# A change to a kernel

A Trainium2 kernel in raw Bass. Each change is traced through the code before it is run; then its result is given, and at the end why.

## The inputs

From the reference program:

~~~python
kernel_name = 'mk_audio_tower_d2_tok_audfeat256_r4_0ecc2e'
~~~

The reference program's inputs, by name, type and shape:

~~~text
x: float32 [8, 4, 750]
L0_tok_conv_w: float32 [9, 4, 4, 3]
L0_tok_conv_b: float32 [9, 4]
L0_tok_bn_gamma: float32 [9, 4]
L0_tok_bn_beta: float32 [9, 4]
L0_tok_bn_mean: float32 [9, 4]
L0_tok_bn_var: float32 [9, 4]
L0_tok_out_w: float32 [64, 4, 1]
L0_tok_out_b: float32 [64]
L0_attn_Q: float32 [8, 32, 64]
L0_attn_K: float32 [8, 32, 64]
L0_attn_VO: float32 [8, 64, 64]
L0_ffn_gate_w: float32 [64, 8]
L0_ffn_gate_b: float32 [8]
L0_ffn_w1: float32 [8, 64, 256]
L0_ffn_b1: float32 [8, 256]
L0_ffn_w2: float32 [8, 256, 64]
L0_ffn_b2: float32 [8, 64]
L1_attn_pos_phases: float32 [4096, 32]
L1_attn_window_deltas: float32 [5]
L1_attn_mc_w: float32 [64, 64]
L1_attn_mc_b: float32 [64]
L1_attn_hop_w1: float32 [96, 64]
L1_attn_hop_b1: float32 [64]
L1_attn_hop_w2: float32 [64, 132]
L1_attn_hop_b2: float32 [132]
L1_attn_cpe_w: float32 [64, 32]
L1_attn_cpe_b: float32 [32]
L1_attn_ve_w: float32 [64, 64]
L1_attn_ve_b: float32 [64]
L1_attn_kce_w: float32 [64, 64]
L1_attn_kce_b: float32 [64]
L1_attn_ksk_w1: float32 [128, 64]
L1_attn_ksk_b1: float32 [64]
L1_attn_ksk_w2: float32 [64, 32]
L1_attn_ksk_b2: float32 [32]
L1_attn_sg_w1: float32 [64, 32]
L1_attn_sg_b1: float32 [32]
L1_attn_sg_w2: float32 [32, 1]
L1_attn_sg_b2: float32 [1]
L1_attn_ln_g: float32 [64]
L1_attn_ln_b: float32 [64]
L1_attn_out_w: float32 [64, 64]
L1_attn_out_b: float32 [64]
L1_ffn_router_w1: float32 [64, 32]
L1_ffn_router_b1: float32 [32]
L1_ffn_router_w2: float32 [32, 6]
L1_ffn_router_b2: float32 [6]
L1_ffn_expert_w1: float32 [6, 64, 64]
L1_ffn_expert_b1: float32 [6, 64]
L1_ffn_expert_w2: float32 [6, 64, 64]
L1_ffn_expert_b2: float32 [6, 64]
L1_ffn_expert_w3: float32 [6, 64, 64]
L1_ffn_expert_b3: float32 [6, 64]
~~~

## The kernel

This version passes the check below. Parts that the changes do not touch are left out, as marked.

~~~python
from contextlib import ExitStack
import concourse.bass as bass
import numpy as np
from concourse import mybir
F32 = mybir.dt.float32
BF16 = mybir.dt.bfloat16
U32 = mybir.dt.uint32
ALU = mybir.AluOpType
ACT = mybir.ActivationFunctionType
AX = mybir.AxisListType.X
B, CIN, L, D = 8, 4, 750, 64
NP, NJ, R = 4, 6, 125
NT, NG = NP * NJ, NP * NJ * 2
HALF = L // 2
# ... lines 15 to 35 left out
NBIAS = 861
def build(nc, t, out):
    with ExitStack() as ctx:
# ... lines 39 to 56 left out
        bias = sb("bias", [128, NBIAS])
# ... lines 58 to 60 left out
        big = sb("big", [128, 2])
# ... lines 62 to 65 left out
        W, at = {}, 0
# ... lines 67 to 75 left out
        ASIZE = 37660
        arena = sb("arena", [128, ASIZE])
        def view(at, shape, dt=F32, parts=128):
            n = int(np.prod(shape))
            w = n if dt != BF16 else (n + 1) // 2
            assert at + w <= ASIZE, (at, shape)
            v = arena[0:parts, at:at + w]
            if dt != F32:
                v = v.bitcast(dt)
            if len(shape) > 1:
                dims = [f"d{i}" for i in range(len(shape))]
                v = v.rearrange(f"p ({' '.join(dims)}) -> p {' '.join(dims)}", **dict(zip(dims[1:], shape[1:])))
            return v, at + w
        Fw, at = view(0, [NB * KT, 160], parts=96)
        Wout1, at = view(at, [NS * B, D], parts=97)
        Wout = Wout1[0:96]
        P4, at = view(at, [256], parts=4)
        W96, at = view(at, [256], parts=96)
        xc1, at = view(at, [SEG], parts=97)
        xc = xc1[0:96]
        xs, at = view(at, [SEG], parts=96)
        xr, at = view(at, [SEG], parts=96)
        bmask, at = view(at, [B], parts=96)
        m24, at = view(at, [NS * B], parts=96)
        R4, at = view(at, [96], parts=4)
        bn, at = view(at, [3, NB], parts=96)
        ppt, at = view(at, [NJ * R], parts=PP)
        phases, at = view(at, [NJ * PP + WN], parts=R)
        ppx, at = view(at, [NJ, PP], parts=R)
        qload, at = view(at, [2, 2, 192])
        voload, at = view(at, [2, 4, D])
        early = [("hop1b", 128), ("kskb", 128), ("kcet", 128), ("kce", 64), ("kb1", 1), ("kceb", 1)]
        wearly, at = view(at, [sum(n for _, n in early)])
# ... lines 109 to 115 left out
        assert at <= ASIZE - 3 * 768
        PPF = sb("PPF", [128, L])
        QH, at = view(0, [B, 2, L])
        KH, at = view(at, [B, 2, L])
        CT, at = view(at, [2, 4, L])
        PR, at = view(at, [4, 2, 2 * THIRD], parts=R)
        NS_, at = view(at, [3, THIRD], BF16)
        MX, at = view(at, [2, 2, 4], parts=R)
        M1, at = view(at, [2, 4], parts=R)
        MR, at = view(at, [2, 4], parts=R)
        NM, at = view(at, [2, 64], BF16, parts=R)
        MT, at = view(at, [2, 126], BF16, parts=12)
        RD, at = view(at, [2, 4], parts=R)
        OT, at = view(at, [8, D], parts=R)
        OC, at = view(at, [2, 8, D + 1], parts=R)
        RC, at = view(at, [2, 8], parts=R)
        OR, at = view(at, [D], parts=R)
        XSQ, at = view(at, [NJ, D], parts=R)
        lnb, at = view(at, [4, NJ], parts=R)
        LG, at = view(at, [NJ, E0], parts=R)
        LD, at = view(at, [NJ, E0], parts=R)
        EQ, at = view(at, [NJ, E0], parts=R)
        OH, at = view(at, [NJ, E0], parts=R)
        SO, at = view(at, [NJ + 1, E0], parts=R)
        PX, at = view(at, [NJ, E0], parts=R)
        r1, at = view(at, [9, NJ], parts=R)
        w1p, at = view(0, [4, F0])
        w2e, at = view(at, [E0, 2, D])
        XB, at = view(at, [4, 8, 128])
        XBT, at = view(at, [4, 2 * CH])
        HM, at = view(at, [2, 2, 2, 2 * CH])
        YT, at = view(at, [4, 2 * CH])
        msk = SQ[:, 0, :]
        mski = msk.bitcast(U32)
        assert at <= ASIZE - 3 * 768
        HG, at = view(0, [2 * L])
        KG, at = view(at, [2 * L])
        SG, at = view(at, [2 * L])
        CX, at = view(at, [2 * L])
        CV1 = at + NJ * 256
        CV, at = view(at, [3 * NJ, 2, 2, D], parts=R)
        TC1 = at + 2 * NJ * 128
        CS0 = at
        TC, at = view(at, [6 * NJ, PH, PP], parts=R)
        TK1 = at + NJ * 128
        TK, at = view(at, [3 * NJ, 2, 2, PP], parts=R)
        SC1 = at + 2 * NJ * 128
        SC, at = view(at, [6 * NJ, PH, PP], parts=R)
        SK1 = at + NJ * 128
        SK, at = view(at, [3 * NJ, 2, 2, PP], parts=R)
        both = 6 * NJ * PH * PP + 3 * NJ * 4 * PP
        CS = arena[0:R, CS0:CS0 + 2 * both].rearrange("r (i n p) -> r i n p", i=2, p=PP)
        KS = arena[0:R, CS0 + 6 * NJ * PH * PP:CS0 + 6 * NJ * PH * PP + 2 * both]\
# ... lines 169 to 171 left out
        QF, at = view(at, [8, 2 * R])
        PT, at = view(at, [4, 4, PH, PP], parts=R)
        UV, at = view(at, [2, 4, PP], parts=R)
        UT, at = view(at, [4, 4, PP], parts=R)
        SM, at = view(at, [4, 2, 2, R], parts=R)
        ST, at = view(at, [2, NJ, 2, D])
        WS, at = view(at, [NG * PH], parts=R)
        WA, at = view(at, [4, NG * PH], parts=R)
        WE, at = view(at, [2 * NJ * PH, WN], parts=R)
        WX, at = view(at, [2 * NJ * PH, WN], parts=R)
        GA, at = view(at, [6, NG], parts=R)
        hdl, at = view(at, [WN], parts=R)
        WG, at = view(at, [NJ, 10], parts=R)
        pos1, at = view(at, [L])
        assert at <= ASIZE - 3 * 768, at
# ... lines 187 to 193 stand in the diff
        SEL, at = view(at, [3, 2, D])
        ramp, at = view(at, [6])
        b3r, at = view(at, [2, D])
        GP, at = view(at, [2, 2 * NJ, D], parts=R)
        RH, at = view(at, [2, L])
        GL, at = view(at, [2 * NJ, E1], parts=R)
        GE, at = view(at, [2 * NJ, E1], parts=R)
        GO, at = view(at, [2 * NJ, E1], parts=R)
        GC, at = view(at, [2 * NJ, E1], parts=R)
        GW, at = view(at, [2 * NJ, E1], parts=R)
# ... lines 204 to 209 stand in the diff
                S[n] = ctx.enter_context(nc.semaphore(n))
        sem(*[f"bank_full{i}" for i in range(8)], *[f"bank_free{i}" for i in range(8)])
        sem(*[f"{what}{k}" for k in range(4) for what in ("centred", "squared", "variance", "normed")])
        sem("dve_chain", "act_chain", "pool_chain", "rstd0")
        sem("zeroed", "dma_conv", "dma_weights", "consts", "w96", "conv_w", "bn_var", "bn_rstd",
            "conv_x", "vo_ready", "xbuf_zero",
            "ppt", "ppf", "trig_r", "trig_done")
# ... lines 217 to 223 stand in the diff
            "route1", "route1_ex", "route1_pad", "select", "shift_rows", "out_bias", "out_scaled", "stored")
        gathered = [S["gathered0"], S["gathered1"], S["gathered2"], S["gathered3"]]
# ... lines 226 to 244 stand in the diff
            return slice(NJ * (p % 3), NJ * (p % 3) + NJ)
        def held2(p):
            return slice(2 * NJ * (p % 3), 2 * NJ * (p % 3) + 2 * NJ)
        def phases_of(p, heads, keys):
            return (heads[:, held2(p)].rearrange("r g h p -> r (g h p)"),
# ... lines 250 to 255 left out
        for i in range(NB):
            mm = [(2, 0, 0, SEG, 0)]
            for tap, shift in ((1, 2 ** i), (0, 2 ** (i + 1))):
                q, r = divmod(shift, SEG)
                if q < NS:
                    mm.append((tap, q, r, SEG, 0))
                if q + 1 < NS and r:
                    mm.append((tap, q + 1, 0, r, SEG - r))
            taps.append(mm)
        mx, im, pos, sums, kept, sl, sx, tx, sy = (r1[:, i, :] for i in range(9))
        steps1 = [(p, th, ep) for p in range(NP) for th in range(2) for ep in range(3)]
# ... lines 267 to 270 left out
        todo = [("step", k) for k in range(len(steps1) + 3)]
# ... lines 272 to 275 left out
        for x in range(NT + 16):
            p, k = divmod(x, NJ)
            if x < NT:
                events.append(("features", x))
            if x < NT and k in (0, 2):
                events.append(("chunk", 3 * p + 1 + k // 2))
            if 1 <= x <= NT:
                events.append(("masked", x - 1))
            if 2 <= x < NT + 2:
                events.append(("retrieved", x - 2))
# ... lines 286 to 289 left out
            if p + 2 < NP:
                events.append([("gathered", p + 2), ("centre", 1, p + 2), ("variance", 1, p + 2),
                               ("normalize", 1, p + 2), ("transpose", 1, p + 2), ("mean", p + 2)][k])
            for p in range(NP):
                for n, name in enumerate((("centre", 2), ("variance", 2), ("normalize", 2), ("transpose", 2),
                                          ("product", 0), ("centre", 3), ("variance", 3), ("transpose", 3))):
                    if norm_at[p][n] == x:
                        events.append((*name, p))
            for p in range(NP):
                if 0 <= x - gate_at[p] <= 3:
                    events.append((("router", "logit", "weighed", "gates")[x - gate_at[p]], p))
            if x == ROOM:
                events.append(("room", 0))
            for _ in range(PER if x >= FIRST else 0):
                k = todo[0][1]
                if x > gate_at[steps1[min(k, len(steps1) - 1)][0]] + 3:
                    events.append(todo.pop(0))
# ... lines 307 to 310 left out
        for b in range(B):
            if b:
                lns.append((2, b - 1))
            if b == 1:
                lns += [(1, 3), (1, 3 + NP)]
        lns.append((2, B - 1))
# ... lines 317 to 375 left out
        before = [("proj", 0, 0, qk, th, a) for th in range(2) for qk in range(2) for a in range(2)]
# ... lines 377 to 379 left out
        after = [("out", b, j, h) for j in range(4, NJ) for h in range(2)]
# ... lines 381 to 391 left out
        def ring_emptied(eng, job):
            k = ring_at[job]
            eng.wait_ge(ring_free[k % RB], k // RB + 1)
# ... lines 395 to 451 left out
        def _(pe):
# ... lines 453 to 527 left out
            for k in range(len(jobs) - 8, len(jobs)):
                pe.wait_ge(free[k % 8], k // 8 + 1)
            def ring(job):
# ... lines 531 to 535 left out
                if kind == "proj":
                    _, p, g, qk, th, a = job
# ... lines 538 to 544 left out
                elif kind == "score":
                    _, q, i = job
# ... lines 547 to 563 left out
                elif kind == "xt":
                    _, k_, b, h = job
# ... lines 566 to 584 left out
                elif kind == "pos":
                    b = job[1]
                    pe.wait_ge(S["onehot"], b + 1)
# ... lines 588 to 680 left out
            pe.wait_ge(S["w_late"], 16 * 3)
# ... lines 682 to 722 left out
            def hidden(p):
                for h in range(2):
                    emptied(pe, ("xt", 1, p, h))
                for th in range(2):
                    cols = slice(p * L + th * HALF, p * L + (th + 1) * HALF)
                    own = slice(p % 2 * L + th * HALF, p % 2 * L + (th + 1) * HALF)
                    for name, w in (("hop", W["hop1"]), ("sg", W["sg1"])):
                        ps, done = take(pe, (name, p, th))
                        pe.matmul(ps[0:w.shape[1], 0:HALF], w, XT[:, cols], start=True, stop=True).then_inc(done, 1)
# ... lines 732 to 735 left out
                    pe.matmul(ps[:, 0:HALF], W["ksm"], CX[:, own], start=False, stop=True).then_inc(done, 1)
# ... lines 737 to 751 left out
            def gate_sums(p):
                pe.wait_ge(S["gate"], p + 1)
                for name, m in (("gcum", triu), ("gtot", ones)):
                    ps, done = take(pe, (name, p))
                    pe.matmul(ps[0:R, 0:2 * NJ], m[0:R, 0:R], GA[:, 0, 2 * NJ * p:2 * NJ * (p + 1)],
                              start=True, stop=True).then_inc(done, 1)
            def features(x):
# ... lines 759 to 762 left out
                for a in range(2):
                    ps, done = take(pe, ("qf", x, a))
                    pe.transpose(ps[:, 0:R], QQ[:, g + a, :], ident[0:R, 0:R])
                    pe.transpose(ps[:, R:2 * R], FF[:, g + a, :], ident[0:R, 0:R]).then_inc(done, 1)
            def masked(x):
                p, j = divmod(x, NJ)
                g = 2 * NJ * (p % 3) + 2 * j
                for k in range(2):
                    ps, done = take(pe, ("sm", x, k))
                    for a in range(2):
                        if k == 0:
                            emptied(pe, ("qf", x, a))
# ... lines 775 to 777 left out
                if j < NJ - 1:
                    ps, done = take(pe, ("state", x))
# ... lines 780 to 784 left out
            def retrieved(x):
                p, j = divmod(x, NJ)
                g = 2 * NJ * (p % 3) + 2 * j
                emptied(pe, ("sm", x, 0))
                emptied(pe, ("sm", x, 1))
                if j:
                    pe.wait_ge(S["state"], p * (NJ - 1) + j)
                ps, done = take(pe, ("ret", x))
# ... lines 793 to 800 left out
            def product(p):
                pe.wait_ge(S["out_scaled"], 1)
                for h in range(2):
                    emptied(pe, ("xt", 2, p, h))
                for h in range(2):
                    ps, done = take(pe, ("product", p, h))
                    for n in range(3):
                        c = p * L + (3 * h + n) * R
# ... lines 809 to 811 left out
            def router(p):
                if p == 0:
                    pe.wait_ge(S["w_late"], 16 * 11)
                for th in range(2):
                    emptied(pe, ("xt", 3, p, th))
                for th in range(2):
                    cols = slice(p * L + th * HALF, p * L + (th + 1) * HALF)
                    ps, done = take(pe, ("rh", p, th))
                    pe.matmul(ps[0:64, 0:HALF], W["rw1"], XT[:, cols], start=True, stop=True).then_inc(done, 1)
            def logit(p):
                for th in range(2):
                    emptied(pe, ("rh", p, th))
                ps, done = take(pe, ("lg", p))
# ... lines 825 to 828 left out
            def gates(p):
                if p == 0:
                    pe.wait_ge(S["select"], 1)
                pe.wait_ge(S["route1_pad"], p + 1)
                for th in range(2):
                    ps, done = take(pe, ("gt", p, th))
                    for n in range(3):
                        j = 3 * th + n
                        last = pe.transpose(ps[:, n * R:(n + 1) * R],
# ... lines 838 to 843 stand in the diff
                for a in range(2):
                    r = slice(64 * a, 64 * a + 64)
                    ps, done = take(pe, ("l1", k, a))
                    pe.matmul(ps[:, 0:HALF], e1w[r, ep, :], XT[r, cols], start=True, stop=True,
                              tile_position=(64 * a, 0)).then_inc(done, 1)
            def gate_spread(k):
                p, th, ep = steps1[k]
                emptied(pe, ("gt", p, th))
                for a in range(2):
                    r = slice(64 * a, 64 * a + 64)
                    ps, done = take(pe, ("gate", k, a))
                    pe.matmul(ps[:, 0:HALF], SEL[r, ep].rearrange("r e d -> r (e d)"),
                              GT[r, p % 2, th * HALF:(th + 1) * HALF], start=True, stop=True,
                              tile_position=(64 * a, 0)).then_inc(done, 1)
            def layer2(k):
                ep = steps1[k][2]
                for a in range(2):
                    emptied(pe, ("l1", k, a))
                    ps, done = take(pe, ("l2", k, a))
                    pe.matmul(ps[:, 0:HALF], e2w[:, ep, :], H1[(2 * k + a) % 4], start=True, stop=True)\
# ... lines 864 to 869 stand in the diff
                ps, done = take(pe, ("l3", n))
                for a in range(2):
                    pe.matmul(ps[64 * a:64 * a + 64, 0:HALF], b3r[:, a, :], GT[:, p % 2, th * HALF:(th + 1) * HALF],
                              start=True, stop=False, tile_position=(0, 64 * a))
                for ep in range(3):
                    for a in range(2):
                        last = pe.matmul(ps[64 * a:64 * a + 64, 0:HALF], e3w[:, ep, :], H2[6 * (n % 2) + 2 * ep + a],
                                         start=False, stop=(ep == 2), tile_position=(0, 64 * a))
                last.then_inc(done, 1)
            def turned(n):
                emptied(pe, ("l3", n))
                ps, done = take(pe, ("yt", n))
# ... lines 882 to 885 left out
            ps, done = take(pe, "out_bias")
            pe.matmul(ps[0:R, 0:128], QF[:, 0, 0:R], W["outw"], start=True, stop=True).then_inc(done, 1)
            for event in events:
# ... lines 889 to 902 left out
                elif kind == "retrieved":
                    retrieved(x)
                elif kind == "product":
                    product(event[2])
                elif kind == "router":
# ... lines 908 to 913 stand in the diff
                    if x < len(steps1):
                        layer1(x)
                    if 1 <= x <= len(steps1):
                        gate_spread(x - 1)
                        layer2(x - 1)
# ... lines 919 to 923 left out
        def _(sp):
# ... lines 925 to 956 left out
            sp.dma_start(w1p[0:64], t["L0_ffn_w1"][0:4].rearrange("e d f -> d e f")).then_inc(S["w_late"], 16)
            sp.dma_start(w1p[64:128], t["L0_ffn_w1"][4:8].rearrange("e d f -> d e f")).then_inc(S["w_late"], 16)
            sp.dma_start(w2e.rearrange("f e h d -> f (e h) d"),
                         t["L0_ffn_w2"].rearrange("e (h f) d -> f (e h) d", h=2)).then_inc(S["w_late"], 16)
            sp.wait_ge(S["scattered"], 16 * NG)
# ... lines 962 to 965 left out
            for e in range(4):
                emptied(sp, ("yb", e, 0))
                emptied(sp, ("yb", e, 1))
                sp.dma_start(ybuf[2 * e * ROWS:2 * (e + 1) * ROWS].rearrange("(r c) d -> r (c d)", r=128),
                             XB[:, e].rearrange("r c x -> r (c x)")).then_inc(S["y_stored"], 16)
            sp.wait_ge(S["late_zero"], 1)
            for a in range(2):
                r = slice(64 * a, 64 * a + 64)
                w2, w3 = (t["L1_ffn_expert_w" + str(n)].rearrange("(ep e) d h -> e d ep h", e=2) for n in (2, 3))
                sp.dma_start(e1w[r].rearrange("d ep (e h) -> d (ep e) h", e=2),
                             t["L1_ffn_expert_w1"].rearrange("e d h -> d e h")).then_inc(S["w_late"], 16)
                sp.dma_start(e2w[r, :, 64 * a:64 * a + 64], w2[a]).then_inc(S["w_late"], 16)
                sp.dma_start(e3w[r], w3[a]).then_inc(S["w_late"], 16)
                sp.dma_start(b3r[64 * a:64 * a + E1, a, :], t["L1_ffn_expert_b3"]).then_inc(S["w_late"], 16)
            for n in range(2 * NP):
                p, th = divmod(n, 2)
                emptied(sp, ("yt", n))
# ... lines 983 to 987 left out
        def _(pool):
            n_ = [0]
            def link(ins):
                n_[0] += 1
                ins.then_inc(S["pool_chain"], 1)
                pool.wait_ge(S["pool_chain"], n_[0])
# ... lines 994 to 1047 left out
            for h in range(2):
                pool.wait_ge(full[jobs[("xt", 0, 0, h)] % 8], jobs[("xt", 0, 0, h)] // 8 + 1)
            values_ready(0)
            for job in order:
# ... lines 1052 to 1067 left out
                elif kind == "sum":
                    _, b, j = job
# ... lines 1070 to 1093 left out
                elif kind == "choose":
                    b = job[1]
                    pool.wait_ge(S["onehot"], b + 1)
# ... lines 1097 to 1105 left out
                elif kind == "slots":
                    b = job[1]
                    tiles = slice(NJ * b, NJ * b + NJ)
# ... lines 1109 to 1119 left out
                elif kind == "scatter":
                    _, b, j = job
                    p, a = b % NP, b // NP
                    g = b * NJ + j
                    pool.indirect_dma_start(out=xbuf, out_offset=bass.IndirectOffsetOnAxis(ap=slot_in[:, g:g + 1],
                                                                                           axis=0),
                                            in_=XN[:, p, j, a, :], in_offset=None, bounds_check=E0 * ROWS - 1,
                                            oob_is_err=False).then_inc(S["scattered"], 16)
            pool.memset(big[:, 0:1], 1.0e4).then_inc(S["big"], 1)
            pool.memset(big[:, 1:2], -1.0e4).then_inc(S["big"], 1)
# ... lines 1130 to 1137 left out
            pool.iota(out=pos1, pattern=[[1, L]], base=1, channel_multiplier=0,
# ... lines 1139 to 1147 left out
            for event in events:
                kind, x = event[0:2]
                if kind == "weights":
                    g = slice(2 * NJ * x, 2 * NJ * (x + 1))
# ... lines 1152 to 1156 left out
                elif kind == "room":
                    k = jobs[("ao", NT - 1)]
                    pool.wait_ge(full[k % 8], k // 8 + 1)
                    pool.memset(b3r, 0.0)
                    pool.memset(e2w, 0.0).then_inc(S["late_zero"], 1)
                    link(pool.memset(GP, 0.0))
                    for n in range(4):
                        link(pool.iota(out=ramp[32 * n:32 * n + 32, :], pattern=[[1, 6]], base=0,
# ... lines 1165 to 1170 stand in the diff
                ps, done = filled(act, ("conv", i))
                if i == 0:
                    act.wait_ge(S["w96"], 1)
                act.activation(xr, ps[0:96, 0:SEG], ACT.Relu, bias=W96[:, PAR + i:PAR + i + 1]).then_inc(done, 1)
                if i == 4:
                    for qk in range(2):
                        for a in range(2):
                            ps, done = filled(act, ("qkp", qk, a))
                            act.wait_ge(S["zeroed"], 1)
                            act.activation(qkp[:, a, qk, :], ps[:, 0:256], ACT.Copy).then_inc(done, 1)
                if i == 5:
                    ps, done = filled(act, "kcet")
                    act.activation(W["kcet"][0:64, 0:64], ps[0:64, 0:64], ACT.Copy)
                    act.activation(W["kcet"][0:64, 64:128], ps[0:64, 0:64], ACT.Copy).then_inc(done, 1)
                    ps2, done2 = filled(act, "kb")
                    act.activation(W["kb"], ps2[:, 0:1], ACT.Identity, bias=W["kb1"]).then_inc(done2, 1)
                    for h in range(2):
                        ps, done = filled(act, ("ppt", h))
                        act.activation(ppt[:, h * HALF:(h + 1) * HALF], ps[0:PP, 0:HALF], ACT.Copy)\
                           .then_inc(done, 1)
                if i == 6:
                    ps, done = filled(act, "ksm")
                    for a in range(2):
                        r = slice(64 * a, 64 * a + 64)
                        last = act.activation(W["ksm"][r, 64 * a:64 * a + 64], ps[r, 0:64], ACT.Copy)
                    last.then_inc(done, 1)
                    for h in range(2):
                        ps, done = filled(act, ("ppf", h))
                        act.activation(PPF[:, h * HALF:(h + 1) * HALF], ps[:, 0:HALF], ACT.Identity, bias=W["hopb"])\
                           .then_inc(done, 1)
            for n, (half, s) in enumerate(halves):
                if n % 2:
                    ps, done = filled(act, ("h0", half, s))
                    act.activation(H[:, :, 2 * s + half].rearrange("r p a d -> r a p d"),
                                   ps[0:R, :].rearrange("r (a p d) -> r a p d", a=2, p=NP), ACT.Copy).then_inc(done, 1)
# ... lines 1206 to 1213 left out
            def to_xt(k, p):
                for h in range(2):
                    ps, done = filled(act, ("xt", k, p, h))
                    act.activation(XT[:, p * L + h * HALF:p * L + (h + 1) * HALF], ps[:, 0:HALF], ACT.Copy)\
# ... lines 1218 to 1222 left out
            act.activation(trig[:, 0, :], trig[:, 0, :], ACT.Sin, bias=halfpi[0:R, :], scale=-1.0)\
               .then_inc(S["trig_done"], 1)
            to_xt(0, 0)
            def projected(job):
                _, p, g, qk, th, a = job
                k = ring_at[job]
                act.wait_ge(S["ring_full"], k + 1)
                act.activation((QH if qk == 0 else KH)[:, p + NP * a, g, th * HALF:(th + 1) * HALF],
                               ring_bank[k % RB][:, 0:HALF], ACT.Copy,
# ... lines 1232 to 1239 left out
            def ctx_out(m):
# ... lines 1241 to 1244 left out
                act.activation(CT[:, b % 2, hp, th * THIRD:(th + 1) * THIRD], ctx_bank[:, 0:THIRD], ACT.Copy)\
                   .then_inc(S["ctx_out"], 1)
            def copied(job):
                _, b, j, h = job
# ... lines 1249 to 1252 left out
                act.activation(OC[:, n % 2, 4 * h:4 * h + 4, :], ring_bank[k % RB][0:R, 0:4 * (D + 1)]
                               .rearrange("r (h c) -> r h c", c=D + 1), ACT.Copy).then_inc(ring_free[k % RB], 1)
            def weigh(b):
                act.wait_ge(S["route_ld"], b + 1)
                act.activation(LD, LD, ACT.Exp).then_inc(S["route_ex"], 1)
# ... lines 1258 to 1273 left out
            def copy_out(name, dst):
                ps, done = filled(act, name)
                k = jobs[name]
                act.activation(dst, ps[0:dst.shape[0], 0:dst.shape[1]], ACT.Copy).then_inc(done, 1)
            for e in range(4):
                copy_out(("xbt", e, 0), XBT[:, e, 0:CH])
            for kind, e in ffn_order:
                if kind == "h1":
                    for fh in range(2):
                        for nn in range(2):
                            ps, done = filled(act, ("h1", e, 0, fh, nn))
                            act.activation(HM[:, e % 2, 0, fh, nn * CH:(nn + 1) * CH], ps[:, 0:CH], ACT.Relu,
                                           bias=W["b1"][:, 2 * e + fh:2 * e + fh + 1]).then_inc(done, 1)
                elif kind == "y":
                    for nn in range(2):
                        ps, done = filled(act, ("y", e, nn))
                        act.activation(YT[:, e, nn * CH:(nn + 1) * CH], ps[:, 0:CH], ACT.Identity,
                                       bias=W["b2"][:, e:e + 1]).then_inc(done, 1)
                else:
                    copy_out(("yb", e, 0), XB[0:RW, e, 0:4, :].rearrange("r c d -> r (c d)"))
            def hidden(p):
                for th in range(2):
# ... lines 1296 to 1298 left out
                    for name, dst, b_, w in (("sg", SG, W["sgb1"], 64), ("ksk", KG, W["kb"], 128)):
                        ps, done = filled(act, (name, p, th))
                        act.activation(dst[0:w, own], ps[0:w, 0:HALF], ACT.Gelu, bias=b_[0:w, :]).then_inc(done, 1)
            def squash(p):
# ... lines 1303 to 1309 left out
                act.activation(GA[:, 0, g].rearrange("r (n c) -> r n c", c=2), WG[:, :, 8:10], ACT.Sigmoid).then_inc(S["gate"], 1)
# ... lines 1311 to 1317 left out
            def cosines(p):
# ... lines 1319 to 1321 left out
                for i, x in enumerate(phases_of(p, TC, TK)):
                    act.wait_ge(S["absd"], 2 * p + i + 1)
                    act.activation(x, x, ACT.Sin, bias=halfpi[0:R, :], scale=-PI).then_inc(S["cosines"], 1)
            def memory_features(q):
                p, c = divmod(q, 3)
                g = slice(2 * NJ * (p % 3) + 4 * c, 2 * NJ * (p % 3) + 4 * c + 4)
                tiles = slice(NJ * (p % 3) + 2 * c, NJ * (p % 3) + 2 * c + 2)
                act.wait_ge(S["rg"], p + 1)
                act.wait_ge(S["gate"], p + 1)
                for n in range(4):
                    v = CV[:, tiles.start + n // 2, n % 2, 1, :]
                    act.activation(v, v, ACT.Copy, scale=GA[:, 0, 4 * q + n:4 * q + n + 1])
                act.wait_ge(S["prod"], q + 1)
                for n in range(4):
                    key = 4 * (tiles.start + n // 2) + n % 2
                    act.activation(QQ[:, g.start + n, 64:128].rearrange("r (i p) -> r i p", i=2), KS[:, :, key, :],
                                   ACT.Copy, scale=GA[:, 5, 4 * q + n:4 * q + n + 1])
                for i, x in ((0, TK), (1, SK)):
                    act.activation(FF[:, g, 64 + 32 * i:96 + 32 * i].rearrange("r (j a) p -> r j a p", a=2),
                                   x[:, tiles, 1], ACT.Copy)
                    last = act.activation(FF[:, g, 32 * i:32 * i + 32].rearrange("r (j a) p -> r j a p", a=2),
                                          trig[:, i, 2 * c * PP:(2 * c + 2) * PP]
                                          .rearrange("r (j p) -> r j p", p=PP)
                                          .unsqueeze(2).to_broadcast([R, 2, 2, PP]), ACT.Copy)
                last.then_inc(S["memory"], 1)
            def feature_tiles(x):
                for a in range(2):
                    ps, done = filled(act, ("qf", x, a))
                    if x >= 4:
                        k = jobs[("ret", x - 4)]
                        act.wait_ge(full[k % 8], k // 8 + 1)
                    act.activation(QF[:, (2 * x + a) % 8, :], ps[:, 0:2 * R], ACT.Copy).then_inc(done, 1)
            def retrieved_out(x):
                p, j = divmod(x, NJ)
                ps, done = filled(act, ("ret", x))
                act.wait_ge(S["h_pre"], p + 1)
                act.activation(XN[:, p, j].rearrange("r a d -> r (a d)"), ps[0:R, 0:128], ACT.Copy)\
                   .then_inc(done, 1)
            def router_hidden(p):
                for th in range(2):
                    ps, done = filled(act, ("rh", p, th))
                    if p >= 2:
                        k = jobs[("lg", p - 2)]
                        act.wait_ge(full[k % 8], k // 8 + 1)
                    act.activation(RH[0:64, p % 2, th * HALF:(th + 1) * HALF], ps[0:64, 0:HALF], ACT.Relu,
                                   bias=W["rb1"][0:64, :]).then_inc(done, 1)
# ... lines 1368 to 1375 left out
            def gate_tiles(p):
                if p == 0:
                    i = jobs[("ret", 3 * NJ - 1)]
                    act.wait_ge(full[i % 8], i // 8 + 1)
                for th in range(2):
                    ps, done = filled(act, ("gt", p, th))
                    if p >= 2:
                        k = jobs[("l3", 2 * (p - 2) + 1)]
                        act.wait_ge(full[k % 8], k // 8 + 1)
                    act.activation(GT[:, p % 2, th * HALF:(th + 1) * HALF], ps[:, 0:HALF], ACT.Copy).then_inc(done, 1)
            def hidden1(k):
                ep = steps1[k][2]
                for a in range(2):
                    ps, done = filled(act, ("l1", k, a))
                    if k >= 2:
                        n = jobs[("l2", k - 2, a)]
                        act.wait_ge(full[n % 8], n // 8 + 1)
                    act.activation(H1[(2 * k + a) % 4], ps[:, 0:HALF], ACT.Relu, bias=W["e1b"][:, ep:ep + 1])\
                       .then_inc(done, 1)
            def summed(n):
                ps, done = filled(act, ("l3", n))
                if n >= 2:
# ... lines 1398 to 1411 stand in the diff
            act.wait_ge(full[k % 8], k // 8 + 1)
            act.activation(W["outw"], W["outw"], ACT.Copy, scale=W["lng"]).then_inc(S["out_scaled"], 1)
            for event in events:
                kind, x = event[0:2]
                if kind == "centre":
# ... lines 1417 to 1438 left out
                    softmaxes(x)
                elif kind == "weighed":
                    last_softmax(x)
                elif kind == "gates":
                    gate_tiles(x)
# ... lines 1444 to 1451 stand in the diff
        def _(dve):
            n_ = [0]
            def link(ins):
                n_[0] += 1
                ins.then_inc(S["dve_chain"], 1)
                dve.wait_ge(S["dve_chain"], n_[0])
            link(dve.memset(Fw, 0.0))
            ps, done96 = filled(dve, "w96")
# ... lines 1460 to 1465 left out
            for s in range(NS):
                r = slice(32 * s, 32 * s + 32)
# ... lines 1468 to 1477 left out
            dve.sem_inc(S["w96"], 1)
            dve.sem_inc(done96, 1)
            for i in range(NB):
# ... lines 1481 to 1483 left out
                if i == 5:
                    dve.wait_ge(S["dma_prep"], 16 * len(prep))
                    for h2 in range(2):
                        r = slice(64 * h2, 64 * h2 + 64)
# ... lines 1488 to 1490 left out
                emptied(dve, ("conv", i))
# ... lines 1492 to 1494 left out
                if i == 6:
                    x0, x1 = phases, trig[:, 0, :]
                    dve.tensor_scalar(x0[:, NJ * PP:], bias[0:R, WD:WD + WN], 0.1, None, ALU.mult)
# ... lines 1498 to 1504 left out
            for n, (half, s) in enumerate(halves):
                if n % 2 == 0:
                    ps, done = filled(dve, ("h0", half, s))
                    dve.tensor_copy(H[:, :, 2 * s + half].rearrange("r p a d -> r a p d"),
                                    ps[0:R, :].rearrange("r (a p d) -> r a p d", a=2, p=NP)).then_inc(done, 1)
            for half, s in halves:
                emptied(dve, ("h0", half, s))
# ... lines 1512 to 1541 left out
            for job in before:
                if job[0] == "proj" and job[3] == 1:
                    _, p, g, qk, th, a = job
# ... lines 1545 to 1548 left out
            for job in order:
# ... lines 1550 to 1553 left out
                if job[0] == "score":
                    _, q, i = job
# ... lines 1556 to 1574 left out
                elif job[0] == "xt":
                    _, which, b, h = job
# ... lines 1577 to 1580 left out
                elif job[0] == "logits":
                    dve.tensor_tensor(LG, ps[0:R, 0:NJ * E0].rearrange("r (g e) -> r g e", e=E0),
                                      rows(bias[0:R, GB:GB + E0], NJ), ALU.add).then_inc(done, 1)
                    ring_emptied(dve, job)
                elif job[0] == "choose":
                    link(dve.reduce_max(mx, LG, AX))
                    dve.tensor_tensor(LD, LG, over(mx, NJ, E0), ALU.subtract).then_inc(S["route_ld"], 1)
# ... lines 1588 to 1590 left out
                    dve.tensor_tensor(OH, rows(iota8, NJ), over(im, NJ, E0), ALU.is_equal).then_inc(S["onehot"], 1)
                elif job[0] == "pos":
                    b = job[1]
                    link(dve.tensor_tensor(PX, ps[0:R, 0:NJ * E0].rearrange("r (g e) -> r g e", e=E0), OH, ALU.mult))
                    dve.sem_inc(done, 1)
                    dve.wait_ge(S["route_ex"], b + 1)
# ... lines 1597 to 1607 left out
                elif job[0] == "sum":
                    _, b, j = job
# ... lines 1610 to 1614 left out
                elif job[0] == "out" and job in after:
                    _, b, j, h = job
# ... lines 1617 to 1644 left out
            dve.wait_ge(S["big"], 2)
# ... lines 1646 to 1658 left out
            def residual(p):
# ... lines 1660 to 1662 left out
                dve.tensor_tensor(v, v, rows(bias[0:R, OBX:OBX + 128], NJ), ALU.add).then_inc(S["h_pre"], 1)
# ... lines 1664 to 1676 left out
            def tokens_out(p, h):
                for i in range(NJ * p + 3 * h, NJ * p + 3 * h + 3):
# ... lines 1679 to 1682 left out
                    dve.tensor_tensor(TK[:, n].rearrange("r k a p -> r (k a p)"), ps[0:R, 256:384],
                                      bias[0:R, KSB:KSB + 128], ALU.add).then_inc(done, 1)
# ... lines 1685 to 1687 left out
                    if p and i == NJ * p:
                        dve.wait_ge(S["gate"], p)
# ... lines 1690 to 1757 left out
            def masked(x):
                p, j = divmod(x, NJ)
                for k2 in range(2):
                    ps, done = filled(dve, ("sm", x, k2))
                    if x >= 4 and k2 == 0:
                        k = jobs[("ret", x - 4)]
# ... lines 1764 to 1766 left out
                if j < NJ - 1:
                    ps, done = filled(dve, ("state", x))
# ... lines 1769 to 1775 left out
                    dve.sem_inc(done, 1)
            ng = 2 * NJ
            m1, i1, d2, x2, ww, w1_, m2, t2 = (g1[:, i, :] for i in range(8))
            def choices(p):
                ps, done = filled(dve, ("lg", p))
                link(dve.tensor_tensor(GL, ps[0:R, 0:ng * E1].rearrange("r (g e) -> r g e", e=E1),
                                       rows(bias[0:R, RB2:RB2 + E1], ng), ALU.add))
                dve.sem_inc(done, 1)
# ... lines 1784 to 1797 left out
            def route(p):
# ... lines 1799 to 1812 left out
                if p >= 2:
                    k = jobs[("gt", p - 2, 1)]
                    dve.wait_ge(full[k % 8], k // 8 + 1)
                dve.tensor_copy(GP[:, p % 2, :, 0:E1], GW)\
                   .then_inc(S["route1_pad"], 1)
            def gated(k):
                n, ep = divmod(k, 3)
# ... lines 1820 to 1833 stand in the diff
                v = H[:, p, 3 * th:3 * th + 3].rearrange("r j a d -> r (j a d)")
                dve.tensor_tensor(v, v, ps[0:R, 0:3 * 128], ALU.add).then_inc(done, 1)
            ps, done = filled(dve, "out_bias")
            link(dve.tensor_tensor(bias[0:R, OBX:OBX + 128].rearrange("r (a d) -> r a d", a=2),
                                   ps[0:R, 0:128].rearrange("r (a d) -> r a d", a=2),
                                   rows(bias[0:R, OB:OB + D], 2), ALU.add))
            dve.sem_inc(S["out_bias"], 1)
            dve.sem_inc(done, 1)
            for event in events:
# ... lines 1843 to 1863 left out
                elif kind == "product":
                    p = event[2]
                    for h in range(2):
                        ps, done = filled(dve, ("product", p, h))
# ... lines 1868 to 1870 left out
                elif kind == "centre":
                    p = event[2]
                    for i in range(NJ if x == 2 else 0):
                        emptied(dve, ("ret", NJ * p + i))
                    for h in range(2 if x == 3 else 0):
                        emptied(dve, ("product", p, h))
                    centre(x, p, pairs(XN if x == 2 else H, p), pairs(XN, p))
                elif kind == "variance":
# ... lines 1879 to 1884 stand in the diff
                    if 1 <= x <= len(steps1):
                        gated(x - 1)
                    if x >= 5 and x % 3 == 2:
                        added(x // 3 - 1)
_INS = ['x', 'L0_tok_conv_w', 'L0_tok_conv_b', 'L0_tok_bn_gamma', 'L0_tok_bn_beta', 'L0_tok_bn_mean',
        'L0_tok_bn_var', 'L0_tok_out_w', 'L0_tok_out_b', 'L0_attn_Q', 'L0_attn_K', 'L0_attn_VO',
# ... lines 1891 to 1898 left out
def kernel(**inputs):
# ... lines 1900 to 1907 left out
    out = nc.dram_tensor("out_0", (B, L, D), F32, kind="ExternalOutput").ap()
# ... lines 1909 to 1911 left out
~~~

## The check

Each version is built for the chip and then run in the instruction-level simulator with its race detector on. The run must end, and the outputs must be finite and agree with the reference within bounds. A version can fail by a data race, a semaphore race, a deadlock, NaN or inf, wrong values, a read of memory that it has not written, or a refusal by the build. The simulator fills memory that was never written with NaN and refuses most reads of bytes that still belong to an earlier tile.

## Change 1, to the kernel above

~~~diff
--- before.py
+++ after.py
@@ -187,7 +187,6 @@
         H2 = [arena[:, at_ + n * HALF:at_ + n * HALF + HALF] for at_ in (CV1, TC1, SC1) for n in range(4)]
         H1 = [arena[:, at_ + n * HALF:at_ + n * HALF + HALF] for at_ in (TK1, SK1) for n in range(2)]
         GT, _ = view(CV1 + NJ * 256, [2, L])
-        H2R = [arena[:, TC1 + 2 * NJ * 128 + n * HALF:TC1 + 2 * NJ * 128 + n * HALF + HALF] for n in range(4)]
         e1w, at = view(0, [3, 128])
         e2w, at = view(at, [3, 128])
         e3w, at = view(at, [3, D])
@@ -204,6 +203,8 @@
         g1, at = view(at, [8, 2 * NJ], parts=R)
         YS, at = view(at, [2, HALF])
         assert at <= 4 * 2 * L, at
+        BB, at_b = view(at - 2 * HALF, [3 * 130])
+        assert at_b <= 4 * 2 * L, at_b
         S = {}
         def sem(*names):
             for n in names:
@@ -217,7 +218,7 @@
         sem("ring_full", "ring_free0", "ring_free1", "ring_free2", "ring_free3", "v_ready", "mx_ready", "shift_in", "shift_dma0", "shift_dma1",
             "st_done", "exp_done", "pv_done", "ctx_out",
             "att_h", "rc_ready", "lnb_sum", "lnb_x", "lnb_ssq", "lnb_done", "onehot_sum", "pos_ready", "memory", "big_set", "dma_prep")
-        sem("late_zero", "w_late", "big", "route_ld", "route_ex", "onehot", "slots", "scattered", "xb_loaded0", "xb_loaded1", "xb_loaded2", "xb_loaded3",
+        sem("late_zero", "b2_laid", "w_late", "big", "route_ld", "route_ex", "onehot", "slots", "scattered", "xb_loaded0", "xb_loaded1", "xb_loaded2", "xb_loaded3",
             "y_stored", "gathered0", "gathered1", "gathered2", "gathered3",
             "pos", "cx", "hop_act", "tanh", "width", "gate", "warg", "wexp", "wab", "gc", "rg", "sines", "absd",
             "cosines", "prod", "qf_ready", "state", "h_pre", "lnx",
@@ -226,19 +227,27 @@
         full = [S[f"bank_full{i}"] for i in range(8)]
         free = [S[f"bank_free{i}"] for i in range(8)]
         jobs = {}
+        named = []
+        def released(name):
+            if name[0] == "l2":
+                name = ("gate",) + name[1:]
+            k = jobs[name]
+            return free[k % 8], len([n for n in named[k % 8:k + 1:8] if not shared(n)])
+        def shared(name):
+            return name[0] == "l2"
         def take(pe, name):
             k = len(jobs)
             jobs[name] = k
+            named.append(name)
             if k >= 8:
-                pe.wait_ge(free[k % 8], k // 8)
+                pe.wait_ge(*released(named[k - 8]))
             return bank[k % 8], full[k % 8]
         def filled(eng, name):
             k = jobs[name]
             eng.wait_ge(full[k % 8], k // 8 + 1)
             return bank[k % 8], free[k % 8]
         def emptied(eng, name):
-            k = jobs[name]
-            eng.wait_ge(free[k % 8], k // 8 + 1)
+            eng.wait_ge(*released(name))
         def pairs(buf, p):
             return buf[:, p].rearrange("r j a d -> r (j a) d")
         def held(p):
@@ -838,6 +847,12 @@
                                             GP[:, p % 2, 2 * j:2 * j + 2].rearrange("r a c -> r (a c)"),
                                             ident[0:R, 0:R])
                     last.then_inc(done, 1)
+            def bias3():
+                pe.wait_ge(S["b2_laid"], 1)
+                ps, done = take(pe, ("b3",))
+                for n in range(3):
+                    last = pe.matmul(ps[:, 0:D], BB[:, 128 * n:128 * n + 128], e3w[:, n, :], start=(n == 0), stop=(n == 2))
+                last.then_inc(done, 1)
             def layer1(k):
                 p, th, ep = steps1[k]
                 cols = slice(p * L + th * HALF, p * L + (th + 1) * HALF)
@@ -864,6 +879,8 @@
                         .then_inc(done, 1)
             def layer3(n):
                 p, th = divmod(n, 2)
+                if not n:
+                    emptied(pe, ("b3",))
                 for ep in range(3):
                     for a in range(2):
                         emptied(pe, ("gate", 3 * n + ep, a))
@@ -908,6 +925,8 @@
                     router(x)
                 elif kind == "logit":
                     logit(x)
+                    if not x:
+                        bias3()
                 elif kind == "gates":
                     gates(x)
                 elif kind == "step":
@@ -1165,6 +1184,13 @@
                                          channel_multiplier=-1, allow_small_or_imprecise_dtypes=True))
                     pool.tensor_scalar(SEL.rearrange("r p e d -> r (p e) d"), over(ramp, 6, D), 0.0, None,
                                        ALU.is_equal).then_inc(S["select"], 1)
+                    link(pool.memset(BB, 0.0))
+                    spots = BB.rearrange("h (ep c) -> h ep c", ep=3)
+                    for e in range(2):
+                        r = slice(64 * e, 64 * e + 64)
+                        pool.tensor_copy(spots[r, :, e], W["e2b"][r, :])
+                        link(pool.tensor_copy(spots[r, :, 64 + e], W["e2b"][r, :]))
+                    pool.tensor_scalar(W["e2b"], W["e2b"], -1.0, None, ALU.mult).then_inc(S["b2_laid"], 1)
         @block.scalar
         def _(act):
             for i in range(NB):
@@ -1398,14 +1424,6 @@
                     k = jobs[("yt", n - 2)]
                     act.wait_ge(full[k % 8], k // 8 + 1)
                 act.activation(YS[:, n % 2, :], ps[:, 0:HALF], ACT.Copy).then_inc(done, 1)
-            def hidden2(k):
-                ep = steps1[k][2]
-                for a in range(2):
-                    ps, done = filled(act, ("l2", k, a))
-                    if k >= 2:
-                        emptied(act, ("gate", k - 2, a))
-                    act.activation(H2R[(2 * k + a) % 4], ps[:, 0:HALF], ACT.Relu, bias=W["e2b"][:, ep:ep + 1])\
-                       .then_inc(done, 1)
             act.wait_ge(S["dma_weights"], 16 * len(wd))
             act.activation(QF[:, 0, 0:R], ones[:, 0:R], ACT.Copy, scale=W["lnb"]).then_inc(S["shift_rows"], 1)
             k = jobs["out_bias"]
@@ -1444,8 +1462,6 @@
                 elif kind == "step":
                     if x < len(steps1):
                         hidden1(x)
-                    if 1 <= x <= len(steps1):
-                        hidden2(x - 1)
                     if x >= 4 and x % 3 == 1:
                         summed(x // 3 - 1)
         @block.vector
@@ -1820,14 +1836,17 @@
                 if k == 0:
                     i = jobs[("ret", 2 * NJ - 1)]
                     dve.wait_ge(full[i % 8], i // 8 + 1)
+                if k == 0:
+                    dve.wait_ge(S["b2_laid"], 1)
                 for a in range(2):
-                    emptied(dve, ("l2", k, a))
+                    h, _ = filled(dve, ("l2", k, a))
                     g, done = filled(dve, ("gate", k, a))
                     if n >= 2:
                         i = jobs[("l3", n - 2)]
                         dve.wait_ge(full[i % 8], i // 8 + 1)
-                    dve.tensor_tensor(H2[6 * (n % 2) + 2 * ep + a], H2R[(2 * k + a) % 4], g[:, 0:HALF], ALU.mult)\
-                       .then_inc(done, 1)
+                    floor = W["e2b"][:, ep:ep + 1]
+                    dve.scalar_tensor_tensor(H2[6 * (n % 2) + 2 * ep + a], h[:, 0:HALF], floor, g[:, 0:HALF],
+                                             ALU.max, ALU.mult).then_inc(done, 1)
             def added(n):
                 p, th = divmod(n, 2)
                 ps, done = filled(dve, ("yt", n))
@@ -1879,6 +1898,12 @@
                     variance(x, event[2])
                 elif kind == "logit":
                     choices(x)
+                    if not x:
+                        ps, done = filled(dve, ("b3",))
+                        dve.wait_ge(S["w_late"], 16 * 11)
+                    dve.tensor_tensor(b3r[0:64, 0], b3r[0:64, 0], ps[0:64, 0:D], ALU.add)
+                    link(dve.tensor_tensor(b3r[64:128, 1], b3r[64:128, 1], ps[64:128, 0:D], ALU.add))
+                    dve.sem_inc(done, 1)
                 elif kind == "weighed":
                     route(x)
                 elif kind == "step":
~~~

### Trace

1. Hunks in diff order.
 - `H2R` is removed (four HALF-wide buffers).
 - `BB`, 390 columns, is laid over `YS`.
 - Semaphore `b2_laid` is added.
 - `named`, `released` and `shared` make `take` and `emptied` skip "l2" releases.
 - PE gains `bias3`, a take of `("b3",)`, called at logit 0; `layer3(0)` waits for its release.
 - Pool fills `BB`, negates `W["e2b"]` and increments `b2_laid`.
 - ACT loses `hidden2`.
 - DVE `gated` reads `h` and `g` straight from banks with `scalar_tensor_tensor`.
 - DVE logit adds the b3 bank into `b3r` and calls `sem_inc(done, 1)`.

2. Bank counts. For an "l2" name, `released` switches to the ("gate", k, a) bank and counts the non-shared names there. Example: if a bank's jobs are A, l2, B, its free value is 1 after A and 2 after B. A taker after l2 waits on the gate bank instead. The DVE instruction that increments `done` (gate's) also reads `h`, so one completion covers both banks. `filled` still uses `k // 8 + 1`, and PE still increments `full` for l2. The raw free loop near line 527 runs in the early phase, before any l2 name. The counts agree as long as each non-shared job is released exactly once.

3. Algebra. relu(y + b)·g equals max(y, -b)·g + b·g. The second term through `e3w` should land in `b3r`. `spots` has a stride of 130 while the matmul slices step by 128. For n=1, column 130+e becomes row 2+e; for n=2, 260+e-256 gives row 4+e. The `64 + e` copies give rows 64+2n+e. These are the six experts, placed for both halves. Columns 130, 131, 194, 195 fall only in slice 1, so the mixed strides are right.

4. `BB` space. `at - 2 * HALF` is the start of `YS`, 750 columns, against 390 used. ACT first writes `YS` in `summed(0)`, after l3 0 is full. PE issues `bias3` before that, and matmuls complete in order. Pool's `memset(BB)` is linked, each second copy is linked, and the last `tensor_scalar` posts `b2_laid`. Who else reads `W["e2b"]`? `hidden2` is gone, and `gated(0)` waits for `b2_laid`. The overlay is ordered.

5. Can PE block in `bias3`? Pool lays `BB` after waiting for ("ao", NT-1). `router(0)` already waits `w_late` 16*11, which needs the loads SP issues after `late_zero`, posted after that same ao wait. So ao NT-1 is already behind PE. `e3w` and `b3r` are loaded by the same count (3 + 8 = 11). No cycle appears here.

6. Removed waits. `hidden2` waited for l2 full and, from k=2, for the gate release guarding `H2R`. DVE now takes the l2 full wait through `filled`; `H2` reuse still waits for l3 n-2. Nothing is left uncovered.

7. New operands of `gated`. `h` and `g` are both PSUM tensors; before, one was SBUF `H2R`. The Trainium skill's page on PSUM says a VectorE instruction may take at most one PSUM tensor input, and that a second is read as zeros with no error reported. On the chip this would give wrong products. Whether the builder refuses it is not shown on any printed line, and the described behaviour is silent. This is a fault, but its form in the check is uncertain.

8. DVE logit, x=0. `filled(dve, ("b3",))` waits for full, then `w_late`. Two adds go to `b3r[0:64, 0]` and `b3r[64:128, 1]`; the second is linked and `done` is incremented once. `layer3(0)` waits for that release, so this trip is sound.

9. DVE logit, x=1. Only the fetch of `ps, done` and the `w_late` wait sit under `if not x:`. The two `tensor_tensor` and `sem_inc(done, 1)` stand at the level of `choices(x)`. They therefore run at x=1, 2, 3 as well. What are `ps` and `done` then? They are variables of this event loop, and its product branch also assigns them: `ps, done = filled(dve, ("product", p, h))`. They hold the last such bank or the b3 bank, in either case one already released. Nothing in the logit branch waits for that bank's current `full`.

10. Is the stale read ordered by something else? `choices(1)` waits for ("lg", 1), which orders PE writes up to that job. PE then goes on to steps, taking banks round the eight. A later take of the same bank waits on the free count of its previous job, which may be an ACT job. That release does not wait for DVE's stale read. A PE write and the DVE read of the bank can therefore meet, and the PSUM page makes a same-bank overlap a collision.

11. `b3r` on the repeated trips. `layer3(n)` reads `b3r` as its stationary operand; it waits for the add at `if not n: emptied(pe, ("b3",))`, and for every n it also waits for the gate releases of its own steps. Steps of p=0 start after `gate_at[0] + 3`; the addition at x=1 stands before `gated(0)` on DVE, so the gate waits cover it, but no wait is tied to the DVE additions at x=2 and 3. From x=2 on, their writes and PE's reads of `b3r` can be unordered. The values also drift, since unrelated bank contents are added.

12. The extra `sem_inc`. Each repeated trip adds one to a free semaphore without a job. Later `take` waits on that bank can then pass one release early while ACT or DVE still reads the bank. That breaks the count assumed in step 2, produces a second route to a bank race, and lets different increments meet one wait. No missing increment arises, so a hang is less likely.

13. Ranking. The repeated logit block runs on every schedule at x=1; its first act is an unguarded read of a recycled bank and a write of `b3r`, ahead of the extra increment. A data race is the expected first report, with a semaphore race close behind. The double PSUM operand is the rival: a build refusal if the builder checks it, otherwise wrong values. The forecast is a failure by data race.

Verdict before the run: it fails with a data race (chance of passing: 3 in 100).

### Result

The version was refused by the build.

~~~text
AssertionError: scalar_tensor_tensor: in0 and in1 cannot both be in PSUM; an instruction reads at most one non-scalar input from PSUM (copy one to SBUF first)
  line 1934, in kernel: build(nc, args, out)
  line 1467, in build: @block.vector
  line 1911, in _: gated(x - 1)
  line 1848, in gated: dve.scalar_tensor_tensor(H2[6 * (n % 2) + 2 * ep + a], h[:, 0:HALF], floor, g[:, 0:HALF],
~~~

## Trying a fix

Step 7 found it: line 1848, reached from 1911, gives `scalar_tensor_tensor` the banks `h` and `g` as in0 and in1. One must enter SBUF; `H2`'s slot is already guarded. Step 9's repeated `b3r` adds and `sem_inc` need the `if not x:` level too.

~~~diff
--- before.py
+++ after.py
@@ -1846,6 +1846,7 @@
                         dve.wait_ge(full[i % 8], i // 8 + 1)
                     floor = W["e2b"][:, ep:ep + 1]
-                    dve.scalar_tensor_tensor(H2[6 * (n % 2) + 2 * ep + a], h[:, 0:HALF], floor, g[:, 0:HALF],
-                                             ALU.max, ALU.mult).then_inc(done, 1)
+                    dst = H2[6 * (n % 2) + 2 * ep + a]
+                    link(dve.tensor_copy(dst, h[:, 0:HALF]))
+                    dve.scalar_tensor_tensor(dst, dst, floor, g[:, 0:HALF], ALU.max, ALU.mult).then_inc(done, 1)
             def added(n):
                 p, th = divmod(n, 2)
@@ -1902,7 +1903,7 @@
                         ps, done = filled(dve, ("b3",))
                         dve.wait_ge(S["w_late"], 16 * 11)
-                    dve.tensor_tensor(b3r[0:64, 0], b3r[0:64, 0], ps[0:64, 0:D], ALU.add)
-                    link(dve.tensor_tensor(b3r[64:128, 1], b3r[64:128, 1], ps[64:128, 0:D], ALU.add))
-                    dve.sem_inc(done, 1)
+                        dve.tensor_tensor(b3r[0:64, 0], b3r[0:64, 0], ps[0:64, 0:D], ALU.add)
+                        link(dve.tensor_tensor(b3r[64:128, 1], b3r[64:128, 1], ps[64:128, 0:D], ALU.add))
+                        dve.sem_inc(done, 1)
                 elif kind == "weighed":
                     route(x)
~~~

The linked copy finishes before the second instruction reads `H2` and the gate bank, so each instruction has one PSUM tensor and the gate's `done` still covers both banks. The `b3r` sum and its release happen once. The remaining risk lies in left-out lines: who last touches the columns under `BB` before `room`, and whether Pool is ordered after the load of `W["e2b"]`. Both are likely covered by the wait for ("ao", NT - 1). Chance of passing: 82 in 100.

The patched version passed the check.

The pass confirms that the patched version builds and keeps the check's bounds; it was not run on a chip. The patch cures the fault and keeps `hidden2` and `H2R` out. It gives up the single-instruction product: each `gated` half takes a copy, a wait on `dve_chain` and a product. The `if not x:` hunk was not tested alone. The forecast's two remaining risks were guesses at left-out lines.

## Why change 1 failed

One VectorE instruction may take at most one tensor input from PSUM, by the Trainium skill's PSUM page and by the build's own assertion. `floor`, a pointer scalar from `W["e2b"]`, does not count. Before the change `H2R`, in the arena, was one of the two inputs, and that kept the product legal. A second rule was broken too: each job other than an "l2" releases its bank exactly once, so the `b3r` adds and their `sem_inc` belong under `if not x:`.

On a chip. The build refuses this version, so no program exists and nothing reaches a chip.

The trace in hindsight. The false turn is in step 13. Step 7 quoted the right rule and both operands, and its "uncertain" was fair: no printed line showed a builder check, and the PSUM page describes a silent misread. Step 13 then put this fault below the repeated logit block and forecast a data race. A build refusal comes before any race can be simulated. The one-PSUM-input rule was enough to call the version faulty in every `gated` call; that the build would report it is known only from the message.

Steps 9 to 12 describe a second fault, which the patched version also mends. No run shows whether the race detector would have named it, so a data race from this block is likely at best. In step 9, "in either case one already released" leans on branches of the event loop that are not all printed, so it is likely only.

To carry over. When a change removes an SBUF copy and lets a VectorE instruction read banks directly, count its PSUM tensor inputs: more than one is a build refusal here, and it ranks ahead of any race found elsewhere.
